# A change to a kernel

A Trainium2 kernel in raw Bass. Each change is traced through the code before it is run; then its result is given, and at the end why.

## The inputs

From the reference program:

~~~python
kernel_name = 'mk_conv_attn_hybrid_d2_conv_nchw128_r4_3943ef'
~~~

The reference program's inputs, by name, type and shape:

~~~text
x: float32 [16, 32, 16, 16]
L0_conv_weight_comp: float32 [32, 169]
L0_conv_kpe: float32 [1, 1, 51, 51]
L1_attn_Wq: float32 [32, 32]
L1_attn_bq: float32 [32]
L1_attn_Wk: float32 [32, 32]
L1_attn_bk: float32 [32]
L1_attn_Wv: float32 [32, 32]
L1_attn_bv: float32 [32]
L1_attn_Wo: float32 [32, 32]
L1_attn_bo: float32 [32]
L1_attn_Ws: float32 [32, 1]
L1_attn_bs: float32 [1]
L1_ffn_ffn_w1: float32 [33, 19, 32, 128]
L1_ffn_ffn_b1: float32 [33, 19, 128]
L1_ffn_ffn_w2: float32 [33, 19, 128, 32]
L1_ffn_ffn_b2: float32 [33, 19, 32]
L1_ffn_wq: float32 [33, 19, 32, 32]
L1_ffn_wk: float32 [33, 19, 32, 32]
L1_ffn_wv: float32 [33, 19, 32, 32]
L1_ffn_wo: float32 [33, 19, 32, 32]
L1_ffn_attn_mask: bool [33, 19]
L1_ffn_ffn_mask: bool [33, 19]
~~~

## The kernel

This version passes the check below. Parts that the changes do not touch are left out, as marked.

~~~python
import numpy as np
import concourse.bass as bass
from concourse import mybir
from contextlib import ExitStack
F32 = mybir.dt.float32
BF16 = mybir.dt.bfloat16
I32 = mybir.dt.int32
U32 = mybir.dt.uint32
U8 = mybir.dt.uint8
U16 = mybir.dt.uint16
ALU = mybir.AluOpType
ACT = mybir.ActivationFunctionType
AX = mybir.AxisListType
P = 128
B, C, HW = 16, 32, 16
S = HW * HW
NH = S // P
NG = B * C // P
GB = B // NG
KS = 51
R = KS // 2
YH = P // HW
# ... lines 23 to 26 left out
NOPS, NSTEPS, HID = 19, 33, 128
SCALE = float(np.float32(1.0 / np.sqrt(C)))
DECAY = float(np.exp(np.float32(-0.1)))
NEG = -1e30
FLOOR = -1e29
# ... lines 32 to 45 left out
    ident = np.eye(P, dtype=np.float32)
# ... lines 47 to 53 left out
    rows = np.arange(P)
# ... lines 55 to 84 left out
def build(nc, d):
    with ExitStack() as ctx:
# ... lines 87 to 98 left out
        ident = part(constf, P)
# ... lines 100 to 141 left out
        yT = sb("yT", [P, NG, S])
        hT = sb("hT", [P, NG, S])
# ... lines 144 to 146 left out
        NPB, NTB = 3, 2 * GB
        prob = [sb(f"prob{i}", [P, NH, S]) for i in range(NPB)]
        relu = big[:, 0:GB * NG * S].rearrange("p (q g s) -> p q g s", q=GB, g=NG)
        probT = [big[:, (GB * NG + NH * i) * S:(GB * NG + NH * (i + 1)) * S].rearrange("p (h s) -> p h s", h=NH)
                 for i in range(NTB)]
        nmax = sb("nmax", [P, B, NH])
        esum = sb("esum", [P, B, NH])
        einv = sb("einv", [P, B, NH])
# ... lines 155 to 189 left out
        NWA = 2 * GB * C + 2 * C
        wa = sb("wa", [C, NWA + HID])
        wf = sb("wf", [HID, C + 2])
        w1z = sb("w1z", [P, GB, HID])
        wfs = sb("wfs", [HID, C + 2])
        w2s, b1s, b2s = wfs[:, 0:C], wfs[:, C:C + 1], wfs[:, C + 1:C + 2]
        tabd = nc.dram_tensor("step_table", [NOPS, NSTEPS + 1], I32)
        bank = [ctx.enter_context(nc.psum_tensor(f"bank{i}", [P, 512], F32)) for i in range(8)]
# ... lines 198 to 201 left out
        s_wA, s_wF, s_out = sem("step_attn_weights_loaded"), sem("step_ffn_weights_loaded"), sem("out_stored")
# ... lines 203 to 215 left out
        s_task, s_da, s_dd = sem("task_in_psum"), sem("task_drained_by_act"), sem("task_drained_by_dve")
        s_S, s_nm, s_P, s_ri, s_Pn, s_T, s_PT = (sem(n) for n in (
            "scores_in_psum", "row_max_ready", "exponentials_ready", "row_sums_inverted", "probs_ready",
            "probsT_in_psum", "probsT_copied"))
        s_w1z, s_row, s_op, s_seen, s_wp, s_bd2 = sem("ffn_weights_placed"), sem("token0_in_psum"), sem("op_ready"), sem("op_seen_by_pool"), sem(
# ... lines 221 to 223 left out
        def wait(eng, s, base, k):
            if type(base) is int and base + k <= 0:
                return
            eng.wait_ge(s, base + k)
        RING = 3
        SCORES = (0, 1, 4)
        AHEAD = len(SCORES)
# ... lines 231 to 233 left out
        ATTY = "AAAA"
        YTOK = "DD"
        H0 = "AAAA" + "ADAD"
        LPRE = "ADAD" + "ADAD"
        FF = "ADADAD" + "AD" + "AD" + "AD"
        K_CONVT = len(TOEP)
        K_PRE = K_CONVT + len(CONVT)
        K_CUR = K_PRE + NG
        K_Q = K_CUR + 3
        K_V = K_Q + 2 * NG
        K_CNT = K_V + NG
        K_ATT = K_CNT + 1
        K_YTOK = K_ATT + len(ATTY)
        K_H0 = K_YTOK + len(YTOK)
        STATIC = TOEP + CONVT + PRE + ATTY + YTOK + H0
        assert K_H0 + len(H0) == len(STATIC) and K_ATT == len(TOEP + CONVT + PRE)
        LATT = LPRE + ATTY
# ... lines 251 to 256 stand in the diff
            def __init__(self, owners, at=0, a=0, d=0):
                self.owners, self.at, self.a, self.d = owners, at, a, d
            def bank(self, k):
                return bank[8 - RING + k % RING]
            def fill_wait(self, pe, k):
                if k >= RING:
                    who = self.owners[k - RING]
                    n = count(who, self.owners[:k - RING + 1])
                    wait(pe, s_da if who == "A" else s_dd, self.a if who == "A" else self.d, n)
                elif k == 0:
                    wait(pe, s_da, self.a, 0)
                    wait(pe, s_dd, self.d, 0)
            def filled(self, eng, k):
                wait(eng, s_task, self.at, k + 1)
            def drained(self, eng, k):
                wait(eng, s_da, self.a, count("A", self.owners[:k]))
                wait(eng, s_dd, self.d, count("D", self.owners[:k]))
        st = Tasks(STATIC)
# ... lines 275 to 277 left out
        def flat(ap):
            names = "abcd"[:len(ap.shape) - 1]
            return ap.rearrange(f"p {' '.join(names)} -> p ({' '.join(names)})")
        def next_step(eng, step, reg_r, reg_op, reg_code):
            r = eng.snap(reg_r) + 1
            eng.wait_ge(s_op, r)
            eng.reg_alu(reg_r, reg_r, 1, ALU.add)
            eng.reg_load(reg_op, opi[0:1, 0:1])
            op = eng.snap(reg_op, min_val=0, max_val=NOPS - 1)
            eng.reg_load(reg_code, tab[0:1, bass.ds(op * (NSTEPS + 1) + (NSTEPS - 1) - step, 1)])
        @block.sync
        def _(sp):
# ... lines 290 to 303 left out
            sp.dma_start(flat(maskc[:, :, :]), d["maskc"]).then_inc(s_mask, 16)
# ... lines 305 to 318 left out
            with sp.While(lambda: sp.snap(reg_code) < NONE):
# ... lines 320 to 326 left out
                sp.dma_start(wa[:, :], d["wa"][bass.ds(n, 1), :, :].rearrange("o p n -> (o p) n")).then_inc(s_wA, 16)
                sp.dma_start(wf[:, :], d["wf"][bass.ds(n, 1), :, :].rearrange("o p n -> (o p) n")).then_inc(s_wF, 16)
                f = sp.snap(reg_f)
                sp.wait_ge(s_wA, r * 16)
                sp.wait_ge(s_wF, f)
# ... lines 332 to 343 left out
        def attention_pool(pool, reg_att=None):
            for b in range(B):
                if reg_att is None:
                    pool.wait_ge(s_ri, b + 1)
                else:
                    att = pool.snap(reg_att) + 1
                    pool.wait_ge(s_ri, att)
                    pool.reg_alu(reg_att, reg_att, 1, ALU.add)
                for ih in range(NH):
                    last = nc.gpsimd.tensor_scalar(prob[b % NPB][:, ih, :], prob[b % NPB][:, ih, :], einv[:, b, ih:ih + 1], 1.0,
                                                   ALU.mult, ALU.mult)
                last.then_inc(s_Pn, 1)
        @block.gpsimd
        def _(pool):
# ... lines 358 to 362 left out
            nc.gpsimd.memset(w1z[:, :, :], 0.0).then_inc(s_zero, 1)
            pool.wait_ge(s_bvo, 1)
            for g in range(NG):
                wait(pool, s_da, 0, count("A", STATIC[:K_V + g + 1]))
# ... lines 367 to 370 left out
            reg_att = pool.alloc_register("pool_att")
            pool.reg_mov(reg_att, B)
            reg_code, reg_op, reg_step, reg_kind, reg_r = (
# ... lines 374 to 379 left out
            pool.reg_load(reg_code, tab[0:1, bass.ds(op * (NSTEPS + 1) + NSTEPS, 1)])
            with pool.While(lambda: pool.snap(reg_code) < NONE):
                pool.reg_alu(reg_step, reg_code, 2, ALU.logical_shift_right)
                pool.reg_alu(reg_kind, reg_code, 3, ALU.bitwise_and)
                b = pool.snap(reg_step, min_val=0, max_val=NSTEPS - 1)
                kind = pool.snap(reg_kind)
                nc.gpsimd.memset(seen[:, :], 0.0).then_inc(s_seen, 1)
                with pool.If(kind >= 2):
                    attention_pool(pool, reg_att)
                next_step(pool, b, reg_r, reg_op, reg_code)
# ... lines 390 to 395 stand in the diff
                    wait(pe, s_P, base, b - AHEAD + 1)
                if not masked and b % GB == 0:
                    t.drained(pe, b // GB + 1)
                for ih in range(NH):
                    mm = pe.matmul(bank[SCORES[b % AHEAD]][:, ih * S:(ih + 1) * S], qz[:, b, ih * P:(ih + 1) * P],
                                   keys[:, b // GB, :], start=(ih == 0 or not masked), stop=not masked)
                if not masked:
                    mm.then_inc(s_S, 1)
            def add_mask(b):
                for ih in range(NH):
# ... lines 406 to 431 stand in the diff
                meanwhile()
            if masked:
                pe.wait_ge(s_spk, 1)
                product_pe(pe, st, K_CNT, onesb[:, :], spk[:, :], S)
# ... lines 436 to 450 stand in the diff
            pe.wait_ge(s_w81p, 1)
            cexp = colexp.rearrange("k (t b s) -> k t (b s)", t=2, s=8)
            def table(tb, x, out):
                return pe.matmul(out[:, (x % 5) * 3 * C:(x % 5 + 1) * 3 * C], cexp[:, tb, (HW - 1 - x) * 8:(2 * HW - 1 - x) * 8],
                                 flat(w81p[:, :, :]), start=True, stop=True)
            for x in range(HW):
                mm = table(1, x, bank[4 + x // 5])
            mm.then_inc(s_gb, 1)
            pe.wait_ge(s_zero, 3)
            pe.wait_ge(s_xrev, 16)
            for h in range(NH):
                mm = pe.matmul(bank[1][:, :], ones256[:, :], flat(xrev[:, h, :, :]), start=(h == 0), stop=(h == NH - 1))
            mm.then_inc(s_mean, 1)
            for x in range(HW):
                if x == HW - 1:
                    pe.wait_ge(s_xc, NH)
                mm = table(0, x, bank[(2, 3, 0, 1)[x // 5]])
            mm.then_inc(s_ga, 1)
            for e in range(NE):
# ... lines 470 to 473 left out
                if e == 12:
                    pe.wait_ge(s_sq, 2)
                    for cg in range(CG):
                        mm = pe.matmul(bank[2][:, cg:cg + 1], flat(sqc[:, cg * GB:(cg + 1) * GB, :, :]), ones256[:, 0:1],
                                       start=True, stop=True)
                    mm.then_inc(s_vh, 1)
# ... lines 480 to 483 left out
                st.fill_wait(pe, e)
                a0 = YH - e + HW - 1
                for i in range(3):
                    mm = pe.matmul(st.bank(e)[:, :], rowsel[:, a0 * HW:(a0 + YH) * HW],
                                   flat(gtab[:, 1 if e < YH else 0, i, :, :]), start=(i == 0), stop=(i == 2))
                mm.then_inc(s_task, 1)
            st.drained(pe, K_CONVT)
            pe.wait_ge(s_std, 1)
            for j in range(CG // 2):
                for cg in (2 * j, 2 * j + 1):
                    for hi in range(NH):
                        for q in range(GB):
# ... lines 496 to 500 left out
                            mm = pe.matmul(bank[j][q * 32:q * 32 + rows, (cg % 2) * S:(cg % 2 + 1) * S], left,
                                           flat(toep[:, c, (1 - hi) * YH:(3 - hi) * YH, :]), start=(hi == 0), stop=(hi == 1),
                                           tile_position=(0, q * 32))
                mm.then_inc(s_conv, 1)
            for h in range(NH):
                st.fill_wait(pe, K_CONVT + h)
                for cg in range(CG):
                    if cg % 2 == 0:
                        pe.wait_ge(s_convA if cg % 4 == 0 else s_convD, cg // 4 + 1)
                    mm = pe.matmul(st.bank(K_CONVT + h)[:, cg * GB * B:(cg + 1) * GB * B], convr[:, cg, h * P:(h + 1) * P], pick,
                                   start=True, stop=True)
                mm.then_inc(s_task, 1)
            def transposed(t, k, src, g):
                t.fill_wait(pe, k)
                for h in range(NH):
                    mm = pe.transpose(t.bank(k)[:, h * P:(h + 1) * P], flat(src[:, h, g * GB:(g + 1) * GB, :]), ident)
                mm.then_inc(s_task, 1)
            def values(t, k, src, g, w):
                t.fill_wait(pe, k)
                for h in range(NH):
                    mm = pe.matmul(t.bank(k)[:, h * P:(h + 1) * P], src[:, g, h * P:(h + 1) * P], w, start=True, stop=True)
                mm.then_inc(s_task, 1)
# ... lines 523 to 526 left out
            st.drained(pe, K_CUR)
            st.fill_wait(pe, K_CUR)
            for g in range(NG):
                mm = pe.matmul(st.bank(K_CUR)[0:B, 0:S], wsb[:, g, :], xt[:, g, :], start=(g == 0), stop=(g == NG - 1))
            mm.then_inc(s_task, 1)
            pe.wait_ge(s_wl2, 16)
            product_pe(pe, st, K_CUR + 1, wvl, rep(wor, NG), P)
            product_pe(pe, st, K_CUR + 2, bvc.broadcast_to([C, P]), wor, C)
            for g in range(NG):
                product_pe(pe, st, K_Q + g, bdq[:, :], xt[:, g, :], S)
            for g in range(NG):
                product_pe(pe, st, K_Q + NG + g, bdk[:, :], xt[:, g, :], S)
            pe.wait_ge(s_bdv, 1)
            for g in range(NG):
                values(st, K_V + g, xt, g, bdv[:, :])
# ... lines 542 to 547 stand in the diff
                for g in range(NG):
                    mm = pe.transpose(st.bank(K_YTOK + h)[:, g * P:(g + 1) * P], yT[:, g, h * P:(h + 1) * P], ident)
                mm.then_inc(s_task, 1)
            pe.wait_ge(s_t2, 1)
            for g in range(NG):
                transposed(st, K_H0 + g, tok, g)
            reg_att, reg_task, reg_da, reg_dd = (pe.alloc_register(n) for n in ("pe_att", "pe_task", "pe_da", "pe_dd"))
            pe.reg_mov(reg_att, B)
            reg_wp = pe.alloc_register("pe_weight_products")
# ... lines 557 to 560 left out
            reg_code, reg_op, reg_step, reg_kind, reg_r = (
# ... lines 562 to 569 left out
            def weight_products():
                pe.reg_alu(reg_next, reg_code, 2, ALU.bitwise_and)
                with pe.If(pe.snap(reg_next) != 0):
                    pe.reg_alu(reg_loads, reg_r, 16, ALU.mult)
                    loads = pe.snap(reg_loads)
                    pe.wait_ge(s_wA, loads)
                    for i in range(2):
                        pe.matmul(bank[2 + i][:, 0:P], wa[:, i * GB * C:(i + 1) * GB * C],
                                  rep(wa[:, (2 * GB + i) * C:(2 * GB + i + 1) * C], NG), start=True, stop=True).then_inc(s_wp, 1)
# ... lines 579 to 582 left out
            with pe.While(lambda: pe.snap(reg_code) < NONE):
# ... lines 584 to 586 left out
                kind = pe.snap(reg_kind)
                r = pe.snap(reg_r)
                with pe.If(kind >= 2):
                    att = pe.snap(reg_att)
                    t = Tasks(LATT, pe.snap(reg_task), pe.snap(reg_da), pe.snap(reg_dd))
                    wp = pe.snap(reg_wp)
                    wait(pe, s_bd2, wp, 2)
                    for g in range(NG):
                        product_pe(pe, t, g, bda[:, :], hT[:, g, :], S)
                    def all_values():
# ... lines 597 to 643 stand in the diff
                    wait(act, s_T, base, b - NPB + 1)
                for ih in range(NH):
                    e = nc.scalar.activation(prob[b % NPB][:, ih, :], bank[SCORES[b % AHEAD]][:, ih * S:(ih + 1) * S], ACT.Exp,
                                             bias=nmax[:, b, ih:ih + 1], accum_out=esum[:, b, ih:ih + 1])
                e.then_inc(s_P, 1)
# ... lines 649 to 656 stand in the diff
                n = min(5, HW - 5 * i)
                nc.scalar.activation(gtab[:, t, :, :, 5 * i:5 * i + n].rearrange("p t c x -> p x (t c)"),
                                     src[:, 0:n * 3 * C].rearrange("p (x n) -> p x n", x=n), ACT.Copy).then_inc(s_gcopy[t], 1)
            def ln_squares(n):
                for h in range(NH):
                    act.wait_ge(s_lnc, NH * n + h + 1)
                    nc.scalar.activation(sq[:, h, :, :], xc[:, h, :, :], ACT.Square).then_inc(s_lns, 1)
            def ln_deviation(n):
                act.wait_ge(s_lnv, NH * (n + 1))
                nc.scalar.activation(dev[:, :], var[:, :], ACT.Sqrt, bias=eps[:, :], scale=1.0 / C).then_inc(s_lnd, 1)
# ... lines 667 to 673 left out
            for i in range(2):
                cs = slice(i * C // 2, (i + 1) * C // 2)
                nc.scalar.activation(flat(sqc[:, cs, :, :]), flat(xcc[:, cs, :, :]), ACT.Square).then_inc(s_sq, 1)
            act.wait_ge(s_vh, 1)
            nc.scalar.activation(vhalf[:, :], bank[2][:, 0:CG], ACT.Copy).then_inc(s_vhs, 1)
            act.wait_ge(s_zero, 3)
            act.wait_ge(s_vp, 1)
            nc.scalar.activation(stdv[:, :], bank[3][:, 0:CG], ACT.Sqrt, bias=eps[:, :]).then_inc(s_std, 1)
# ... lines 682 to 690 left out
            def copy(t, k, dst, src):
                t.filled(act, k)
                nc.scalar.activation(dst, src, ACT.Copy).then_inc(s_da, 1)
# ... lines 694 to 697 left out
            nc.scalar.activation(cur[:, :], st.bank(K_CUR)[0:B, 0:S], ACT.Identity, bias=bsr[0:B, :]).then_inc(s_da, 1)
            act.wait_ge(s_zero, 6)
            act.wait_ge(s_bd, 1)
            for g in range(NG):
                k = K_Q + g
                st.filled(act, k)
                for q in range(GB):
                    rows = slice(q * C, (q + 1) * C)
                    cp = nc.scalar.activation(qz[rows, g * GB + q, :], st.bank(k)[rows, 0:S], ACT.Identity,
                                              bias=bqs[rows, :], scale=SCALE)
                cp.then_inc(s_da, 1)
            for g in range(NG):
                k = K_Q + NG + g
                st.filled(act, k)
                nc.scalar.activation(kt[:, g, :], st.bank(k)[:, 0:S], ACT.Identity, bias=bkr).then_inc(s_da, 1)
            def copy_values(t, k, g):
                t.filled(act, k)
                nc.scalar.activation(v[:, :, g * GB:(g + 1) * GB, :].rearrange("p h b c -> p h (b c)"),
                                     t.bank(k)[:, 0:S].rearrange("p (h n) -> p h n", h=NH), ACT.Copy).then_inc(s_da, 1)
            for g in range(NG):
# ... lines 718 to 723 stand in the diff
            ln_squares(1)
            for g in range(NG // 2):
                copy_residual()
            ln_deviation(1)
            for g in range(NG // 2, NG):
                copy_residual()
            nc.scalar.activation(table[:, :], eps[0:1, :], ACT.Exp)
            reg_att, reg_task = act.alloc_register("act_att"), act.alloc_register("act_task")
            act.reg_mov(reg_att, B)
            act.reg_mov(reg_task, len(STATIC))
            reg_code, reg_op, reg_step, reg_kind, reg_r = (
# ... lines 735 to 743 left out
            with act.While(lambda: act.snap(reg_code) < NONE):
# ... lines 745 to 747 left out
                kind = act.snap(reg_kind)
                r = act.snap(reg_r)
                with act.If(kind >= 2):
                    att = act.snap(reg_att)
                    t = Tasks(LATT, act.snap(reg_task))
                    for g in range(0, NG, 2):
                        t.filled(act, g)
                        for q in range(GB):
                            rows = slice(q * C, (q + 1) * C)
                            cp = nc.scalar.activation(qz[rows, g * GB + q, :], t.bank(g)[rows, 0:S], ACT.Copy)
# ... lines 758 to 781 stand in the diff
            chain = {"base": 0, "n": 0}
            def link(ins):
                chain["n"] += 1
                ins.then_inc(s_dve, 1)
                dve.wait_ge(s_dve, chain["base"] + chain["n"])
            dve.wait_ge(s_w81, 16)
            link(nc.vector.tensor_copy(w81p[:, 0, :], w81[:, :]))
            link(nc.vector.tensor_tensor(wres[:, 0, :], w81[:, :], w81p[:, 0, :], ALU.subtract))
            link(nc.vector.tensor_copy(w81p[:, 1, :], wres[:, 0, :]))
# ... lines 791 to 808 left out
            for e in range(NE):
                st.filled(dve, e)
                nc.vector.tensor_tensor(toep[:, :, e, :], st.bank(e)[:, :].rearrange("p (c x) -> p c x", x=HW),
                                        rep(toepk[:, e, :], C), ALU.add).then_inc(s_dd, 1)
                if e == 20:
                    dve.wait_ge(s_std, 1)
                    nc.vector.reciprocal(rstd[:, :], stdv[:, :]).then_inc(s_rstd, 1)
# ... lines 816 to 822 left out
            nc.vector.tensor_scalar(flat(wsb[:, :, :]), colsel, wsr, None, ALU.mult).then_inc(s_bd, 1)
# ... lines 824 to 844 left out
            def pick_op(r):
                dve.wait_ge(s_row, r)
                dve.wait_ge(s_seen, r)
                link(nc.vector.tensor_copy(row[:, :], bank[0][0:1, 0:C]))
                argmax_op(row[:, 0:NOPS])
            def layernorm(n, residual):
# ... lines 851 to 860 left out
                for h in range(NH):
                    dve.wait_ge(s_lns, NH * n + h + 1)
                    nc.vector.tensor_reduce(var[:, h * B:(h + 1) * B], sq[:, h, :, :], AX.X, ALU.add).then_inc(s_lnv, 1)
# ... lines 864 to 869 left out
            def conv_residual(h):
                st.filled(dve, K_CONVT + h)
                nc.vector.tensor_tensor(tok[:, h, :, :], xin[:, h, :, :],
                                        st.bank(K_CONVT + h)[:, :].rearrange("p (c b) -> p b c", b=B), ALU.add).then_inc(s_dd, 1)
                wait(dve, s_dd, 0, count("D", STATIC[:K_CONVT + h + 1]))
            layernorm(0, conv_residual)
            def drain_half(t, k, dst):
                for g in range(1, NG, 2):
                    t.filled(dve, k + g)
                    nc.vector.tensor_copy(dst[:, g, :], t.bank(k + g)[:, 0:S]).then_inc(s_dd, 1)
# ... lines 880 to 887 left out
            nc.vector.memset(spm[:, 0:1], 0.0).then_inc(s_dd, 1)
# ... lines 889 to 891 left out
            nc.vector.memset(spm[:, 0:1], 0.0).then_inc(s_dd, 1)
            wait(dve, s_da, 0, count("A", STATIC[:K_CUR + 1]))
# ... lines 894 to 904 left out
            reg_u, reg_c = dve.alloc_register("dve_unsettled"), dve.alloc_register("dve_chain")
            dve.reg_mov(reg_c, chain["n"])
            dve.reg_load(reg_u, unsettled[0:1, 0:1])
            with dve.If(dve.snap(reg_u) != 0):
                with dve.Fori(0, LIF_BLOCKS) as _i:
                    with dve.If(dve.snap(reg_u) != 0):
                        chain["base"], chain["n"] = dve.snap(reg_c), 0
                        sweeps()
                        dve.reg_alu(reg_c, reg_c, chain["n"], ALU.add)
                        dve.reg_load(reg_u, unsettled[0:1, 0:1])
            chain["base"], chain["n"] = dve.snap(reg_c), 0
            nc.vector.tensor_scalar(spk[:, :], mem[:, :], 1.0, None, ALU.is_ge).then_inc(s_spk, 1)
            nc.vector.tensor_tensor(tokb[:, :, :, :].rearrange("p h b c -> p (h b) c"),
                                    tok[:, :, :, :].rearrange("p h b c -> p (h b) c"), rep(bor, NH * B), ALU.add)
            st.filled(dve, K_CNT)
            link(nc.vector.tensor_scalar(spm[:, :], st.bank(K_CNT)[:, 0:S], 0.5, NEG, ALU.is_lt, ALU.mult))
# ... lines 921 to 957 stand in the diff
                                        ALU.add).then_inc(s_dd, 1)
                wait(dve, s_dd, 0, count("D", STATIC[:K_YTOK + h + 1]))
                if h == NH - 1:
                    dve.sem_inc(s_t2, 1)
            layernorm(1, attention_residual)
            reg_att, reg_task, reg_da, reg_dd = (dve.alloc_register(n) for n in ("dve_att", "dve_task", "dve_da", "dve_dd"))
            dve.reg_alu(reg_c, reg_c, chain["n"], ALU.add)
            dve.reg_mov(reg_att, B)
            reg_wp, reg_ff = dve.alloc_register("dve_weight_products"), dve.alloc_register("dve_ffn_drained")
# ... lines 967 to 971 left out
            reg_code, reg_op, reg_step, reg_kind, reg_r = (
# ... lines 973 to 979 left out
            drain_half(st, K_H0 + NG, hT)
            reg_next = dve.alloc_register("dve_next_kind")
            def weight_diagonals():
                dve.reg_alu(reg_next, reg_code, 2, ALU.bitwise_and)
                with dve.If(dve.snap(reg_next) != 0):
                    wp = dve.snap(reg_wp)
                    for i, (diagonal, scale) in enumerate(((bda, SCALE), (bdv, 1.0))):
                        dve.wait_ge(s_wp, wp + (i + 1))
                        block_diagonal(diagonal, bank[2 + i][:, 0:P], scale).then_inc(s_bd2, 1)
                    dve.reg_alu(reg_wp, reg_wp, 2, ALU.add)
            weight_diagonals()
            with dve.While(lambda: dve.snap(reg_code) < NONE):
# ... lines 992 to 994 left out
                kind = dve.snap(reg_kind)
                r = dve.snap(reg_r)
                with dve.If(kind >= 2):
                    att = dve.snap(reg_att)
                    chain["base"], chain["n"] = dve.snap(reg_c), 0
                    t = Tasks(LATT, dve.snap(reg_task))
                    for g in range(1, NG, 2):
                        t.filled(dve, g)
                        for q in range(GB):
                            rows = slice(q * C, (q + 1) * C)
                            cp = nc.vector.tensor_copy(qz[rows, g * GB + q, :], t.bank(g)[rows, 0:S])
                        cp.then_inc(s_dd, 1)
                    def copy_values(g):
# ... lines 1008 to 1058 stand in the diff
            for i in range(2):
                gs = slice(2 * i, 2 * i + 2)
                nc.vector.tensor_tensor(outT[:, gs, :], outT[:, gs, :], hT[:, gs, :], ALU.add).then_inc(s_fin, 1)
def kernel(**inputs):
    import numpy as _np
    import concourse.bacc as _bacc
    from concourse import mybir as _mybir
    from concourse.bass_utils import run_bass_kernel_spmd as _run
    g = {k: _np.asarray(a) for k, a in inputs.items()}
# ... lines 1068 to 1078 left out
    ff = {n: g["L1_ffn_" + n].reshape((steps,) + g["L1_ffn_" + n].shape[2:])
          for n in ("wq", "wk", "wv", "wo", "ffn_w1", "ffn_b1", "ffn_w2", "ffn_b2")}
    arrays = {
# ... lines 1082 to 1087 left out
        "wa": _np.concatenate([_np.tile(swapped(ff["wq"]), (1, 1, GB)), _np.tile(swapped(ff["wv"]), (1, 1, GB)),
                               swapped(ff["wk"]), ff["wo"], ff["ffn_w1"]], axis=2),
        "wf": _np.concatenate([ff["ffn_w2"], ff["ffn_b1"][:, :, None], _np.tile(ff["ffn_b2"], (1, GB))[:, :, None]], axis=2),
# ... lines 1091 to 1102 left out
~~~

## The check

Each version is built for the chip and then run in the instruction-level simulator with its race detector on. The run must end, and the outputs must be finite and agree with the reference within bounds. A version can fail by a data race, a semaphore race, a deadlock, NaN or inf, wrong values, a read of memory that it has not written, or a refusal by the build. The simulator fills memory that was never written with NaN and refuses most reads of bytes that still belong to an earlier tile.

## Change 1, to the kernel above

~~~diff
--- before.py
+++ after.py
@@ -251,6 +251,10 @@
         HORDER = [("H", 0), ("H", 1), ("H", 2), ("H", 3), ("H", 4), ("H", 5), ("Z", 0), ("Z", 1), ("H", 6), ("H", 7),
                   ("Z", 2), ("Z", 3)]
         assert len(HORDER) == len(FF)
+        MAIN = B - GB + 1
+        YORDER = HORDER[:3] + [("Y", NG - 1)] + HORDER[3:]
+        LATTF = LPRE + ATTY[:NG - 1] + FF[:3] + "A" + FF[3:]
+        K_YF = len(LPRE) + NG - 1
         def count(who, owners):
             return sum(o == who for o in owners)
         class Tasks:
@@ -390,6 +394,26 @@
         def product_pe(pe, t, k, lhsT, rhs, cols):
             t.fill_wait(pe, k)
             pe.matmul(t.bank(k)[:, 0:cols], lhsT, rhs, start=True, stop=True).then_inc(s_task, 1)
+        def turn_pe(pe, base, b):
+            wait(pe, s_Pn, base, b + 1)
+            if b >= 2:
+                wait(pe, s_PT, base, b - 1)
+            for jh in range(NH):
+                for ih in range(NH):
+                    mm = pe.transpose(bank[2 + b % 2][:, jh * S + ih * P:jh * S + (ih + 1) * P],
+                                      prob[b % NPB][:, ih, jh * P:(jh + 1) * P], ident)
+            mm.then_inc(s_T, 1)
+        def weigh_pe(pe, base, t, k0, g):
+            t.fill_wait(pe, k0 + g)
+            if g == 0:
+                t.drained(pe, k0)
+            wait(pe, s_PT, base, GB * (g + 1))
+            for jh in range(NH):
+                for q in range(GB):
+                    b = g * GB + q
+                    mm = pe.matmul(t.bank(k0 + g)[q * C:(q + 1) * C, 0:S], v[:, jh, b, :], probT[b % NTB][:, jh, :],
+                                   start=(jh == 0), stop=(jh == NH - 1), tile_position=(0, q * C))
+            mm.then_inc(s_task, 1)
         def attention_pe(pe, base, t, k0, keys, masked, meanwhile=None):
             def scores(b):
                 if b >= AHEAD:
@@ -406,26 +430,6 @@
                     mm = pe.matmul(bank[SCORES[b % AHEAD]][:, ih * S:(ih + 1) * S], identb, negm[:, ih, :],
                                    start=False, stop=(ih == NH - 1))
                 mm.then_inc(s_S, 1)
-            def turn(b):
-                wait(pe, s_Pn, base, b + 1)
-                if b >= 2:
-                    wait(pe, s_PT, base, b - 1)
-                for jh in range(NH):
-                    for ih in range(NH):
-                        mm = pe.transpose(bank[2 + b % 2][:, jh * S + ih * P:jh * S + (ih + 1) * P],
-                                          prob[b % NPB][:, ih, jh * P:(jh + 1) * P], ident)
-                mm.then_inc(s_T, 1)
-            def weigh(g):
-                t.fill_wait(pe, k0 + g)
-                if not masked and g == 0:
-                    t.drained(pe, k0)
-                wait(pe, s_PT, base, GB * (g + 1))
-                for jh in range(NH):
-                    for q in range(GB):
-                        b = g * GB + q
-                        mm = pe.matmul(t.bank(k0 + g)[q * C:(q + 1) * C, 0:S], v[:, jh, b, :], probT[b % NTB][:, jh, :],
-                                       start=(jh == 0), stop=(jh == NH - 1), tile_position=(0, q * C))
-                mm.then_inc(s_task, 1)
             for b in range(AHEAD):
                 scores(b)
             if meanwhile:
@@ -436,15 +440,14 @@
                 pe.wait_ge(s_negm, 1)
                 for b in range(AHEAD):
                     add_mask(b)
-            for b in range(B):
+            for b in range(MAIN):
                 if b + AHEAD < B:
                     scores(b + AHEAD)
                     if masked:
                         add_mask(b + AHEAD)
-                turn(b)
+                turn_pe(pe, base, b)
                 if b % GB == 0 and b:
-                    weigh(b // GB - 1)
-            weigh(NG - 1)
+                    weigh_pe(pe, base, t, k0, b // GB - 1)
         @block.tensor
         def _(pe):
             pe.wait_ge(s_cb, 16)
@@ -542,6 +545,9 @@
             st.drained(pe, K_V)
             pe.wait_ge(s_vb, NG * NH)
             attention_pe(pe, 0, st, K_ATT, kt, True)
+            for b in range(MAIN, B):
+                turn_pe(pe, 0, b)
+            weigh_pe(pe, 0, st, K_ATT, NG - 1)
             wait(pe, s_da, 0, count("A", STATIC[:K_YTOK]))
             for h in range(NH):
                 st.fill_wait(pe, K_YTOK + h)
@@ -597,47 +603,62 @@
                         for g in range(NG):
                             values(t, NG + g, hT, g, bdv[:, :])
                     attention_pe(pe, att, t, len(LPRE), hT, False, all_values)
-                    pe.reg_alu(reg_wp, reg_wp, 2, ALU.add)
-                    pe.reg_alu(reg_att, reg_att, B, ALU.add)
-                    pe.reg_alu(reg_task, reg_task, len(LATT), ALU.add)
-                    pe.reg_alu(reg_da, reg_da, count("A", LATT), ALU.add)
-                    pe.reg_alu(reg_dd, reg_dd, count("D", LATT), ALU.add)
+                def count_tasks(owners, attended):
+                    if attended:
+                        pe.reg_alu(reg_wp, reg_wp, 2, ALU.add)
+                        pe.reg_alu(reg_att, reg_att, B, ALU.add)
+                    pe.reg_alu(reg_task, reg_task, len(owners), ALU.add)
+                    pe.reg_alu(reg_da, reg_da, count("A", owners), ALU.add)
+                    pe.reg_alu(reg_dd, reg_dd, count("D", owners), ALU.add)
+                def ffn(t, k0, order, att=None):
+                    for i, (what, n) in enumerate(order):
+                        k = k0 + i
+                        if what == "H":
+                            if att is not None and i < 3:
+                                turn_pe(pe, att, MAIN + i)
+                            if i == 0:
+                                pe.wait_ge(s_w1z, r)
+                            gp, q = divmod(n, GB)
+                            product_pe(pe, t, k, w1z[:, q, :], flat(hT[:, 2 * gp:2 * gp + 2, :]), 2 * S)
+                            if i == 2:
+                                t.drained(pe, k0 + 1)
+                                pe.matmul(bank[0][0:1, 0:C], relu[:, 0, 0, 0:1], w2s, start=True, stop=False)
+                                pe.matmul(bank[0][0:1, 0:C], b2s, ident[:, 0:C], start=False, stop=True).then_inc(s_row, 1)
+                        elif what == "Y":
+                            weigh_pe(pe, att, t, k - n, n)
+                        else:
+                            if n == 2:
+                                next_step(pe, b, reg_r, reg_op, reg_code)
+                                weight_products()
+                            t.fill_wait(pe, k)
+                            t.drained(pe, k0 + order.index(("H", GB * (n // 2 + 1) - 1)) + 1)
+                            for q in range(GB):
+                                mm = pe.matmul(t.bank(k)[q * C:(q + 1) * C, 0:S], w2s, relu[:, q, n, :],
+                                               start=True, stop=True, tile_position=(0, q * C))
+                            mm.then_inc(s_task, 1)
                 with pe.If(kind == 2):
+                    att = pe.snap(reg_att)
+                    t = Tasks(LATT, pe.snap(reg_task), pe.snap(reg_da), pe.snap(reg_dd))
+                    for last in range(MAIN, B):
+                        turn_pe(pe, att, last)
+                    weigh_pe(pe, att, t, len(LPRE), NG - 1)
+                    count_tasks(LATT, True)
                     da, dd = pe.snap(reg_da), pe.snap(reg_dd)
                     pe.wait_ge(s_da, da)
                     pe.wait_ge(s_dd, dd)
                     pe.matmul(bank[0][0:1, 0:C], hT[:, 0, 0:1], ident[:, 0:C], start=True, stop=True).then_inc(s_row, 1)
                     next_step(pe, b, reg_r, reg_op, reg_code)
                     weight_products()
-                with pe.If(kind != 2):
-                    t = Tasks(FF, pe.snap(reg_task), pe.snap(reg_da), pe.snap(reg_dd))
-                    pe.wait_ge(s_w1z, r)
-                    for k, (what, n) in enumerate(HORDER):
-                        if what == "H":
-                            gp, q = divmod(n, GB)
-                            product_pe(pe, t, k, w1z[:, q, :], flat(hT[:, 2 * gp:2 * gp + 2, :]), 2 * S)
-                            if k == 1:
-                                wait(pe, s_da, t.a, 1)
-                                pe.matmul(bank[0][0:1, 0:C], relu[:, 0, 0, 0:1], w2s, start=True, stop=False)
-                                pe.matmul(bank[0][0:1, 0:C], b2s, ident[:, 0:C], start=False, stop=True).then_inc(s_row, 1)
-                        else:
-                            if n == 2:
-                                next_step(pe, b, reg_r, reg_op, reg_code)
-                                weight_products()
-                            hid = [i for i, (w, m) in enumerate(HORDER) if w == "H" and m // GB <= n // 2]
-                            t.fill_wait(pe, k)
-                            t.drained(pe, max(i for i in hid if HORDER[i][1] // GB == n // 2) + 1)
-                            for q in range(GB):
-                                mm = pe.matmul(t.bank(k)[q * C:(q + 1) * C, 0:S], w2s, relu[:, q, n, :],
-                                               start=True, stop=True, tile_position=(0, q * C))
-                            mm.then_inc(s_task, 1)
-                    pe.reg_alu(reg_task, reg_task, len(FF), ALU.add)
-                    pe.reg_alu(reg_da, reg_da, count("A", FF), ALU.add)
-                    pe.reg_alu(reg_dd, reg_dd, count("D", FF), ALU.add)
+                with pe.If(kind == 3):
+                    ffn(Tasks(LATTF, pe.snap(reg_task), pe.snap(reg_da), pe.snap(reg_dd)), K_YF, YORDER, pe.snap(reg_att))
+                    count_tasks(LATTF, True)
+                with pe.If(kind == 1):
+                    ffn(Tasks(FF, pe.snap(reg_task), pe.snap(reg_da), pe.snap(reg_dd)), 0, HORDER)
+                    count_tasks(FF, False)
+        def drain_y(act, t, k0, g, dst):
+            t.filled(act, k0 + g)
+            nc.scalar.activation(dst[:, g, :], t.bank(k0 + g)[:, 0:S], ACT.Copy).then_inc(s_da, 1)
         def attention_act(act, base, t, k0, dst, meanwhile=None):
-            def drain(g):
-                t.filled(act, k0 + g)
-                nc.scalar.activation(dst[:, g, :], t.bank(k0 + g)[:, 0:S], ACT.Copy).then_inc(s_da, 1)
             for b in range(B):
                 wait(act, s_nm, base, b + 1)
                 if b >= NPB:
@@ -649,8 +670,7 @@
                 if meanwhile and b < NG // 2:
                     meanwhile(2 * b)
                 if b >= 6 and (b - 6) % GB == 0:
-                    drain((b - 6) // GB)
-            drain(NG - 1)
+                    drain_y(act, t, k0, (b - 6) // GB, dst)
         @block.scalar
         def _(act):
             def copy_table(t, i, src):
@@ -718,6 +738,7 @@
                 copy_values(st, K_V + g, g)
             nc.scalar.activation(table[:, :], eps[0:1, :], ACT.Exp)
             attention_act(act, 0, st, K_ATT, yT)
+            drain_y(act, st, K_ATT, NG - 1, yT)
             nc.scalar.activation(table[:, :], eps[0:1, :], ACT.Sqrt)
             def copy_residual():
                 copy(st, K_H0 + g, outT[:, g, :], st.bank(K_H0 + g)[:, 0:S])
@@ -758,24 +779,35 @@
                         cp.then_inc(s_da, 1)
                     attention_act(act, att, t, len(LPRE), hT, lambda g: copy_values(t, NG + g, g))
                     act.reg_alu(reg_att, reg_att, B, ALU.add)
+                def ffn(t, k0, order):
+                    for i, (what, n) in enumerate(order):
+                        k = k0 + i
+                        if t.owners[k] != "A":
+                            continue
+                        if i == 0:
+                            act.wait_ge(s_w1z, r)
+                        if (what, n) == ("Z", 2):
+                            next_step(act, b, reg_r, reg_op, reg_code)
+                        if what == "Y":
+                            drain_y(act, t, k - n, n, hT)
+                            continue
+                        t.filled(act, k)
+                        if what == "H":
+                            gp, q = divmod(n, GB)
+                            nc.scalar.activation(relu[:, q, 2 * gp:2 * gp + 2, :],
+                                                 t.bank(k)[:, :].rearrange("p (g s) -> p g s", g=2),
+                                                 ACT.Relu, bias=b1s).then_inc(s_da, 1)
+                        else:
+                            nc.scalar.activation(hT[:, n, :], t.bank(k)[:, 0:S], ACT.Identity, bias=b2s).then_inc(s_da, 1)
+                with act.If(kind == 2):
+                    drain_y(act, Tasks(LATT, act.snap(reg_task)), len(LPRE), NG - 1, hT)
                     act.reg_alu(reg_task, reg_task, len(LATT), ALU.add)
-                with act.If(kind == 2):
                     next_step(act, b, reg_r, reg_op, reg_code)
-                with act.If(kind != 2):
-                    t = Tasks(FF, act.snap(reg_task))
-                    act.wait_ge(s_w1z, r)
-                    for k, (what, n) in enumerate(HORDER):
-                        if FF[k] == "A":
-                            if (what, n) == ("Z", 2):
-                                next_step(act, b, reg_r, reg_op, reg_code)
-                            t.filled(act, k)
-                            if what == "H":
-                                gp, q = divmod(n, GB)
-                                nc.scalar.activation(relu[:, q, 2 * gp:2 * gp + 2, :],
-                                                     t.bank(k)[:, :].rearrange("p (g s) -> p g s", g=2),
-                                                     ACT.Relu, bias=b1s).then_inc(s_da, 1)
-                            else:
-                                nc.scalar.activation(hT[:, n, :], t.bank(k)[:, 0:S], ACT.Identity, bias=b2s).then_inc(s_da, 1)
+                with act.If(kind == 3):
+                    ffn(Tasks(LATTF, act.snap(reg_task)), K_YF, YORDER)
+                    act.reg_alu(reg_task, reg_task, len(LATTF), ALU.add)
+                with act.If(kind == 1):
+                    ffn(Tasks(FF, act.snap(reg_task)), 0, HORDER)
                     act.reg_alu(reg_task, reg_task, len(FF), ALU.add)
         @block.vector
         def _(dve):
@@ -921,37 +953,45 @@
             dve.wait_ge(s_mask, 16)
             nc.vector.tensor_tensor(negm[:, :, :], maskc[:, :, :], rep(spm[:, :], NH), ALU.add).then_inc(s_negm, 1)
             nc.vector.memset(mu[:, 0:1], 0.0).then_inc(s_dd, 1)
-            def attention_dve(base, masked, meanwhile=None):
-                def row_max(b):
-                    wait(dve, s_S, base, b + 1)
-                    m = nc.vector.tensor_reduce(nmax[:, b, :], bank[SCORES[b % AHEAD]][:, :].rearrange("p (h j) -> p h j", h=NH), AX.X,
-                                                ALU.max, negate=True)
-                    if masked:
-                        link(m)
-                        m = nc.vector.tensor_scalar(nmax[:, b, :], nmax[:, b, :], -FLOOR, None, ALU.min)
-                    m.then_inc(s_nm, 1)
-                def invert(b):
-                    wait(dve, s_P, base, b + 1)
-                    if masked:
-                        link(nc.vector.tensor_scalar(esum[:, b, :], esum[:, b, :], 1e-30, None, ALU.max))
-                    nc.vector.reciprocal(einv[:, b, :], esum[:, b, :]).then_inc(s_ri, 1)
-                def copy_probT(b):
-                    wait(dve, s_T, base, b + 1)
-                    nc.vector.tensor_copy(flat(probT[b % NTB]), bank[2 + b % 2][:, :]).then_inc(s_PT, 1)
+            def row_max(base, b, masked):
+                wait(dve, s_S, base, b + 1)
+                m = nc.vector.tensor_reduce(nmax[:, b, :], bank[SCORES[b % AHEAD]][:, :].rearrange("p (h j) -> p h j", h=NH),
+                                            AX.X, ALU.max, negate=True)
+                if masked:
+                    link(m)
+                    m = nc.vector.tensor_scalar(nmax[:, b, :], nmax[:, b, :], -FLOOR, None, ALU.min)
+                m.then_inc(s_nm, 1)
+            def invert(base, b, masked):
+                wait(dve, s_P, base, b + 1)
+                if masked:
+                    link(nc.vector.tensor_scalar(esum[:, b, :], esum[:, b, :], 1e-30, None, ALU.max))
+                nc.vector.reciprocal(einv[:, b, :], esum[:, b, :]).then_inc(s_ri, 1)
+            def copy_probT(base, b):
+                wait(dve, s_T, base, b + 1)
+                nc.vector.tensor_copy(flat(probT[b % NTB]), bank[2 + b % 2][:, :]).then_inc(s_PT, 1)
+            def attention_dve(base, masked, early=None, late=None):
                 for b in range(AHEAD):
-                    row_max(b)
-                if meanwhile:
-                    meanwhile(1)
-                invert(0)
-                if meanwhile:
-                    meanwhile(3)
-                for b in range(B):
+                    row_max(base, b, masked)
+                if early:
+                    early(1)
+                invert(base, 0, masked)
+                if early:
+                    early(3)
+                for b in range(MAIN):
                     if b + 1 < B:
-                        invert(b + 1)
+                        invert(base, b + 1, masked)
                     if b + AHEAD < B:
-                        row_max(b + AHEAD)
-                    copy_probT(b)
+                        row_max(base, b + AHEAD, masked)
+                    copy_probT(base, b)
+                    if late and b >= MAIN - 2 - GB and b < MAIN - 2:
+                        late(b - (MAIN - 2 - GB))
+            def attention_rest(base, b, masked):
+                if b + 1 < B:
+                    invert(base, b + 1, masked)
+                copy_probT(base, b)
             attention_dve(0, True)
+            for b in range(MAIN, B):
+                attention_rest(0, b, True)
             def attention_residual(h):
                 st.filled(dve, K_YTOK + h)
                 nc.vector.tensor_tensor(flat(tok[:, h, :, :]), flat(tokb[:, h, :, :]), st.bank(K_YTOK + h)[:, :],
@@ -1008,51 +1048,64 @@
                         t.filled(dve, NG + g)
                         nc.vector.tensor_copy(v[:, :, g * GB:(g + 1) * GB, :].rearrange("p h b c -> p h (b c)"),
                                               t.bank(NG + g)[:, 0:S].rearrange("p (h n) -> p h n", h=NH)).then_inc(s_dd, 1)
-                    attention_dve(att, False, copy_values)
+                    def place_weights(q):
+                        rows = slice(q * C, (q + 1) * C)
+                        if q == 0:
+                            dve.wait_ge(s_da, dve.snap(reg_ff))
+                            dve.wait_ge(s_wA, r * 16)
+                            dve.wait_ge(s_wF, r * 16)
+                        nc.vector.tensor_copy(w1z[rows, q, :], wa[:, NWA:NWA + HID])
+                        if q == GB - 1:
+                            nc.vector.tensor_copy(wfs[:, :], wf[:, :]).then_inc(s_w1z, 1)
+                    attention_dve(att, False, copy_values, place_weights)
+                def count_tasks(owners, attended):
                     dve.reg_alu(reg_c, reg_c, chain["n"], ALU.add)
-                    dve.reg_alu(reg_att, reg_att, B, ALU.add)
-                    dve.reg_alu(reg_task, reg_task, len(LATT), ALU.add)
-                    dve.reg_alu(reg_da, reg_da, count("A", LATT), ALU.add)
-                    dve.reg_alu(reg_dd, reg_dd, count("D", LATT), ALU.add)
-                ff = dve.snap(reg_ff)
-                dve.wait_ge(s_da, ff)
-                dve.wait_ge(s_wA, r * 16)
-                dve.wait_ge(s_wF, r * 16)
-                for q in range(GB):
-                    rows = slice(q * C, (q + 1) * C)
-                    nc.vector.tensor_copy(w1z[rows, q, :], wa[:, NWA:NWA + HID])
-                nc.vector.tensor_copy(wfs[:, :], wf[:, :]).then_inc(s_w1z, 1)
-                chain["base"], chain["n"] = dve.snap(reg_c), 0
+                    if attended:
+                        dve.reg_alu(reg_att, reg_att, B, ALU.add)
+                    dve.reg_alu(reg_task, reg_task, len(owners), ALU.add)
+                    dve.reg_alu(reg_da, reg_da, count("A", owners), ALU.add)
+                    dve.reg_alu(reg_dd, reg_dd, count("D", owners), ALU.add)
+                def ffn(t, k0, order, att=None):
+                    for i, (what, n) in enumerate(order):
+                        k = k0 + i
+                        if att is not None and i in (0, 1, 3):
+                            attention_rest(att, MAIN + (i if i < 3 else 2), False)
+                        if i == 3:
+                            pick_op(r)
+                        if t.owners[k] != "D":
+                            continue
+                        if (what, n) == ("Z", 3):
+                            next_step(dve, b, reg_r, reg_op, reg_code)
+                            weight_diagonals()
+                        t.filled(dve, k)
+                        if what == "H":
+                            gp, q = divmod(n, GB)
+                            nc.vector.tensor_scalar(relu[:, q, 2 * gp:2 * gp + 2, :],
+                                                    t.bank(k)[:, :].rearrange("p (g s) -> p g s", g=2), b1s, 0.0,
+                                                    ALU.add, ALU.max).then_inc(s_dd, 1)
+                        else:
+                            nc.vector.tensor_scalar(hT[:, n, :], t.bank(k)[:, 0:S], b2s, None, ALU.add).then_inc(s_dd, 1)
                 with dve.If(kind == 2):
+                    chain["base"], chain["n"] = dve.snap(reg_c), 0
+                    att = dve.snap(reg_att)
+                    for last in range(MAIN, B):
+                        attention_rest(att, last, False)
                     pick_op(r)
+                    count_tasks(LATT, True)
                     next_step(dve, b, reg_r, reg_op, reg_code)
                     weight_diagonals()
-                with dve.If(kind != 2):
-                    t = Tasks(FF, dve.snap(reg_task), dve.snap(reg_da), dve.snap(reg_dd))
-                    dve.wait_ge(s_w1z, r)
-                    picked = False
-                    for k, (what, n) in enumerate(HORDER):
-                        if FF[k] == "D":
-                            if k > 1 and not picked:
-                                chain["n"] = 0
-                                pick_op(r)
-                                picked = True
-                            if (what, n) == ("Z", 3):
-                                next_step(dve, b, reg_r, reg_op, reg_code)
-                                weight_diagonals()
-                            t.filled(dve, k)
-                            if what == "H":
-                                gp, q = divmod(n, GB)
-                                nc.vector.tensor_scalar(relu[:, q, 2 * gp:2 * gp + 2, :],
-                                                        t.bank(k)[:, :].rearrange("p (g s) -> p g s", g=2), b1s, 0.0,
-                                                        ALU.add, ALU.max).then_inc(s_dd, 1)
-                            else:
-                                nc.vector.tensor_scalar(hT[:, n, :], t.bank(k)[:, 0:S], b2s, None, ALU.add).then_inc(s_dd, 1)
-                    dve.reg_alu(reg_task, reg_task, len(FF), ALU.add)
-                    dve.reg_alu(reg_da, reg_da, count("A", FF), ALU.add)
-                    dve.reg_alu(reg_dd, reg_dd, count("D", FF), ALU.add)
+                with dve.If(kind == 3):
+                    chain["base"], chain["n"] = dve.snap(reg_c), 0
+                    ffn(Tasks(LATTF, dve.snap(reg_task), dve.snap(reg_da), dve.snap(reg_dd)), K_YF, YORDER, dve.snap(reg_att))
+                    count_tasks(LATTF, True)
                     dve.reg_alu(reg_ff, reg_da, 0, ALU.add)
-                dve.reg_alu(reg_c, reg_c, chain["n"], ALU.add)
+                with dve.If(kind == 1):
+                    chain["base"], chain["n"] = dve.snap(reg_c), 0
+                    for q in range(GB):
+                        place_weights(q)
+                    ffn(Tasks(FF, dve.snap(reg_task), dve.snap(reg_da), dve.snap(reg_dd)), 0, HORDER)
+                    count_tasks(FF, False)
+                    dve.reg_alu(reg_ff, reg_da, 0, ALU.add)
             da, dd = dve.snap(reg_da), dve.snap(reg_dd)
             dve.wait_ge(s_da, da)
             dve.wait_ge(s_dd, dd)
~~~

### Trace

1. Hunks in diff order:
 - Constants: `MAIN`, `YORDER`, `LATTF` and `K_YF` are new.
 - PE helpers: `turn` and `weigh` become `turn_pe` (banks 2/3, s_Pn, s_PT, s_T) and `weigh_pe` (ring bank, probT, s_task). `weigh_pe` drains at g == 0 in every case.
 - `attention_pe` stops after MAIN turns. The static pass finishes the rest itself.
 - PE step body: `count_tasks`, `ffn` and branches for kinds 2, 3 and 1. It touches bank 0, ring banks 5-7, hT, relu, w1z and the counter registers.
 - ACT: `drain_y` is lifted out, the last drain moves into the branches, and `ffn` is new.
 - DVE: row_max, invert and copy_probT are lifted out. `attention_rest` and `place_weights` (w1z, wfs, s_w1z, reg_ff) are new, as are `ffn` and its branches.

2. Constants. B = 16, GB = 4, NG = 4, so MAIN = 13. LPRE has 8 letters "ADADADAD", and ATTY[:3] is "AAA". FF[:3] is "ADA", then "A", then FF[3:] = "DADADADAD". K_YF = 11.
 LATTF from index 8 reads: Y0 A, Y1 A, Y2 A, H0(11) A, H1(12) D, H2(13) A, Y3(14) A, H3(15) D, H4(16) A, H5(17) D, Z0(18) A, Z1(19) D, H6(20) A, H7(21) D, Z2(22) A, Z3(23) D. YORDER has 13 entries, matching 11..23, so the lengths agree.

3. Turns. Does any engine wait on a later step of another?
 - The main loop performs turns 0..12 and issues all scores up to 15. DVE at b = 12 has inverted 13, so Pool can normalise 13 and PE's turn 13 at i = 0 proceeds.
 - DVE's `attention_rest(13)` inverts 14 and copies probT 13. Turn 14 needs s_PT >= att+13, given at b = 12. Turn 15 needs att+14, given by the copy of 13.
 - DVE at i = 1 handles 14 and then H1. PE issues turn 14 before H1. At i = 3 DVE copies 15, whose turn PE issued at i = 2.
 - ACT's exp 15 needs s_T >= att+13, that is turn 12.
 No cycle appears here.

4. Bank 0. Scores of b = 15 sit in SCORES[0] = bank 0, and the row matmul writes bank 0 at i = 2. Turn 15 precedes it on PE and waits s_Pn att+16, which follows s_ri, s_P and s_nm for 15. Both readers of the scores have therefore finished. Banks 2/3 are rewritten by `weight_products` at Z2, after `weigh_pe` at i = 3 waited s_PT att+16. Closed.

5. relu against probT. relu is big blocks 0..15, and probT starts at block GB*NG = 16. They are disjoint, so early relu drains do not touch probabilities. The row matmul reads relu[:, 0, 0, 0:1] after `t.drained(pe, k0 + 1)`, which covers the H0 drain. Closed.

6. w1z and wfs. `place_weights` runs at DVE b = 7..10 and waits s_da >= reg_ff, the count after the last FFN, plus s_wA and s_wF. Earlier PE readers of w1z finished before their tasks were drained. ACT's last readers are counted in s_da. s_w1z rises once per step in the attended path (q == 3) and once in kind 1, so it equals r for PE and ACT. Kind 2 now also places, as the old code did.

7. hT operands of the H products. The old form began a fresh `Tasks(FF, ...)`, and its k == 0 branch waited s_da >= a and s_dd >= d, so every attention drain had ended before any H. With LATTF, k starts at 11 and only `who = self.owners[k - RING]` is awaited.
 - H0 (k = 11) reads hT[:, 0:2]. The fill wait covers owners[8] = Y0: 4 + 1 = 5 A drains. Is Y1 covered? ACT drains Y1 after exp 10. Turn 13 waits s_Pn for b = 13, which follows exp 13, issued after Y1's drain on ACT. The Trainium skill's PSUM page states that ScalarE's queue is strict FIFO. The chain gives queue order plus the completion of a later ACT instruction, the same form used where one increment covers several copies. H1 (k = 12) also waits Y1 explicitly.
 - H2 (k = 13) waits Y2. H3 (k = 15) waits H1 on s_dd, and it reads groups 0 and 1 only. Fine.

8. H4: `gp, q = divmod(4, 4)` = (1, 0), so rhs is `flat(hT[:, 2:4, :])`, groups 2 and 3. Group 3 is written by `drain_y(act, t, k - n, n, hT)` for Y3 with k = 14, n = 3, as `dst[:, 3, :]`, incrementing s_da. What does PE wait for before H4?
 - k = 16, k - RING = 13, owners[13] = "A" (H2). n = count of A in owners[:14] = 4 in LPRE + 3 for Y0..Y2 + H0 + H2 = 9. PE waits s_da >= a + 9.
 - Y3's drain is the tenth A. The first fill wait reaching it is k = 17 (H5), with owners[14], n = 10.
 - Other PE waits between Y3 and H4: H3's fill wait, s_dd for H1. The i == 0 and i == 2 branches do not apply, and `product_pe` holds only the fill wait.

9. Could another chain put Y3's drain before H4? ACT's order is H0 relu, H2 relu, Y3 drain, H4 relu, and H4's relu itself waits on H4's matmul. DVE's H3 drain waits only s_task. PE's own matmul of Y3 precedes H4, but the copy into hT is on ACT. PE is released when H2's relu completes (s_da = a + 9), just before ACT starts or finishes the Y3 activation. Nothing on the printed lines orders the write of hT[:, 3, :] against H4's read. The skill's overview says engines run in parallel and synchronise only through semaphores, and the needed count is missing.

10. Later reads: H5 waits the tenth drain. H6 and H7 follow it. Z0 overwrites hT[:, 0] after `t.drained(pe, k0 + order.index(("H", 3)) + 1)`, that is through H3, so all readers of groups 0 and 1 are done. Z2 waits through H7 likewise. Kind 1 keeps FF with k == 0 waits. Kind 2 counts LATT and waits s_da and s_dd in full.

11. Weighing. The deadlock, bank and weight suspicions close. The H4 read against the Y3 drain stands on every kind-3 step: the read may start with group 3 still holding the old key tokens. Wrong values could follow, but the unordered pair is the first thing the detector would meet. The forecast is a data race on hT[:, 3, :] between ACT's write and PE's read.

Verdict before the run: it fails with a data race (chance of passing: 4 in 100).

### Result

The version failed with a data race.

~~~text
RaceCondition: Single-core race (core 0)
WRITE(hT) without proper synchronization with prior op READ(hT) which is PE instruction #585, but this WRITE is only synchronized with PE instructions through #583.
Prior Instruction I-1411 :  PE Matmult wait:S[task_drained_by_act]>=R[PE_tmp_1408] out=[dt.float32@bank6_set:[[512, 128], [1, 512]]] in=[dt.float32@hT_set+512:[[1024, 128], [1, 512]], dt.float32@w1z_set:[[512, 128], [1, 128]]] start_tensor_calc=True stop_tensor_calc=True tile_size=(128, 128) tile_position=(0, 0)  update:S[task_in_psum]++1
Current Instruction I-1994 : ACT Activation wait:S[task_in_psum]>=R[Activation_tmp_1991] out=[dt.float32@hT_set+768:[[1024, 128], [1, 256]]] in=[dt.float32@bank7_set:[[512, 128], [1, 256]], 0, 1, 0] func=ActivationFunctionType.Copy  update:S[task_drained_by_act]++1
~~~

## Trying a fix

Step 8 found it. PE #585, reading `hT_set+512` and writing bank6, is H4 at k = 16; I-1994, copying bank7 to `hT_set+768`, is Y3's drain at k = 14. Before H4, PE needs `s_da` at `t.a + 10`; only attended steps need this.

~~~diff
--- before.py
+++ after.py
@@ -620,4 +620,6 @@
                                 pe.wait_ge(s_w1z, r)
                             gp, q = divmod(n, GB)
+                            if att is not None and n == GB:
+                                t.drained(pe, k0 + order.index(("Y", NG - 1)) + 1)
                             product_pe(pe, t, k, w1z[:, q, :], flat(hT[:, 2 * gp:2 * gp + 2, :]), 2 * S)
                             if i == 2:
~~~

The new call covers tasks 0 to 14, so PE waits for ten A and five D drains before H4 reads groups 2 and 3; H5 to H7 follow in the queue. ACT's Y3 drain needs only the already issued Y3 matmuls, and H1's D drain was awaited before H3, so no cycle arises. H0's reliance on the softmax chain for Y1 should hold. A fault in the later steps, hidden by this early stop, is the remaining risk. Chance of passing: 88 in 100.

The patched version passed the check.

The pass confirms that a wait for Y3's drain before H4 removes the reported race, and that no later fault in the run was hidden by it; the patched version was not run on a chip. The patch cures the fault. It gives up only H4's overlap with Y3's copy, which was the race itself. Moving Y3 one slot earlier would let H4's `fill_wait` reach it, but turn 15 and the token 0 product, both placed under `i == 2` or `i < 3` in the `"H"` branch, would have to be placed anew. The owner letters would stay the same, since tasks 13 and 14 are both "A".

## Why change 1 failed

The deciding rule is in the code: with a ring of three, `fill_wait` for task k waits only for the drain of task k - 3, which frees the bank. Through the count it also covers earlier drains by the same owner, but no drain after task k - 3, even one whose output the task reads. Before the change, `Tasks(FF, ...)` began at k = 0, whose fill wait covered every attention drain.

The Trainium skill's overview says engines synchronise only through semaphores, so a chip could read stale group 3 (not run).

The trace in hindsight. Step 8 decided it: the counts 9 and 10, and k = 17 as the first wait to reach Y3's drain, hold. Step 9 rightly closed the other chains.

Step 7's answer on Y1 and H0 rested on a chain through exp 13 and ACT queue order. The patched version leaves those lines unchanged and passed, so the checker accepts that order. The pass likewise covers the turn, bank 0, relu and weight orders of steps 3 to 6. No second fault showed.

To carry over. When a task list is spliced so that a producer sits inside a ring instead of before a full drain at k = 0, recompute for each consumer which drain its `fill_wait` reaches. In a ring of three it covers the task three back and the earlier tasks of the same owner, not a data dependency two back.
